# A change to a kernel

A Trainium2 kernel in raw Bass. Each change is traced through the code before it is run; then its result is given, and at the end why.

## The inputs

The reference program's inputs, by name, type and shape:

~~~text
x: float32 [50000, 128]
src: int32 [25000]
dst: int32 [25000]
edge_attr_32: float32 [25000, 32]
L0_gnn_W1: float32 [128, 256]
L0_gnn_b1: float32 [256]
L0_gnn_Wf1: float32 [256, 256]
L0_gnn_bf1: float32 [256]
L0_gnn_Wf2: float32 [256, 256]
L0_gnn_bf2: float32 [256]
L0_gnn_W2: float32 [256, 128]
L0_gnn_b2: float32 [128]
L1_gnn_Wq: float32 [128, 128]
L1_gnn_bq: float32 [128]
L1_gnn_Wk: float32 [128, 128]
L1_gnn_bk: float32 [128]
L1_gnn_Wv: float32 [128, 128]
L1_gnn_bv: float32 [128]
L1_gnn_We: float32 [32, 128]
L1_gnn_Wskip: float32 [128, 128]
L1_gnn_bskip: float32 [128]
L1_gnn_W1: float32 [128, 128]
L1_gnn_b1: float32 [128]
L1_gnn_W2: float32 [128, 128]
L1_gnn_b2: float32 [128]
~~~

## The kernel

This version passes the check below. Parts that the changes do not touch are left out, as marked.

~~~python
import concourse.bass as bass
from concourse import mybir
F32 = mybir.dt.float32
F32R = mybir.dt.float32r
BF16 = mybir.dt.bfloat16
I32 = mybir.dt.int32
ALU = mybir.AluOpType
ACT = mybir.ActivationFunctionType
AX = mybir.AxisListType
P = 128
NODES, EDGES = 50000, 25000
D, H2 = 128, 256
HEADS, HC, ED = 4, 32, 32
TE = -(-EDGES // P)
TL = -(-(-(-NODES // P) - TE) // 8) * 8
# ... lines 16 to 23 left out
def skewed(eng, count, steps, ring=4):
    most = max(lag for lag, _ in steps)
    head = -(-(most + ring) // ring) * ring
    turns = (count - head) // ring
    def turn(t, residue):
        for lag, body in steps:
            j = t - lag
            if not isinstance(j, int) or 0 <= j < count:
                body(j, (residue - lag) % ring)
    if turns < 1:
        for t in range(count + most):
            turn(t, t % ring)
        return
    for t in range(head):
        turn(t, t % ring)
    end = head + ring * turns
    with eng.Fori(head, end - ring + 1, ring) as i:
        for c in range(ring):
            turn(i + c, c)
    for t in range(end, count + most):
        turn(t, t % ring)
# ... lines 45 to 48 left out
class Counts:
    def __init__(self):
        self.total = {}
    def phase(self, count, rates, ring=4):
        return Phase(self, count, rates, ring)
class Phase:
    def __init__(self, counts, count, rates, ring):
        self.counts, self.count, self.ring = counts, count, ring
# ... lines 57 to 65 left out
    def at(self, name, j, n=None):
        rate = self.rate[name]
        return j * rate + (self.base.get(name, 0) + (rate if n is None else n))
    def ring_at(self, name, j, s, back=0):
        rate = self.rate[name + "*"]
        return (j - s) * (rate // self.ring) + (self.base.get(name + str(s), 0) + rate * (1 - back))
# ... lines 72 to 106 left out
    def at(self, name, b, q, n=None):
        r = self.rates[name]
        own = r[q] if n is None else n
        late = sum(x for x, e in zip(r, self.early) if not e)
        if isinstance(b, int) and b == 0:
            return self.base.get(name, 0) + sum(x for x, e in zip(r[:q], self.early) if e) + own
        if isinstance(b, int) and b == self.blocks:
            before = sum(x for x, e in zip(r[:q], self.early) if not e)
        else:
            before = sum(r[:q])
        return b * sum(r) + (self.base.get(name, 0) - late + before + own)
# ... lines 118 to 132 left out
def gnn_kernel(nc, a, out):
    tensors = {}
    def sb(name, shape, dt=F32):
        return nc.alloc_sbuf_tensor(name, list(shape), dt)
# ... lines 137 to 142 left out
    S = Sems()
    counts = Counts()
# ... lines 145 to 157 left out
    ident = sb("ident", [P, P])
# ... lines 159 to 180 left out
    psum = [nc.alloc_psum_tensor(f"bank{i}", [P, 512], F32) for i in range(8)]
# ... lines 182 to 191 left out
def prepare(nc, a, S, counts, m):
    ident, lead, carry, psum = m["ident"], m["lead"], m["carry"], m["psum"]
    from contextlib import ExitStack
    ctx = ExitStack()
    def sb(name, shape, dt=F32):
        return ctx.enter_context(nc.sbuf_tensor(name, list(shape), dt))
    with ctx:
# ... lines 199 to 209 left out
        part = sb("part", [P, 1])
# ... lines 211 to 235 left out
        ph = counts.phase(turns, {"sums_in*": 16, "row_floats": 1, "sums_built": 1, "stored*": 16,
                                  "hot": 4, "counted": 4}, ring=2)
        NV = [0]
        with nc.Block() as block:
            @block.sync
            def _(sp):
# ... lines 242 to 245 left out
                for lo in (0, FILL):
                    sp.dma_start(m["x_tab"][lo:lo + SLOTS, :].rearrange("(p n) c -> p n c", p=P),
                                 zeros[:].unsqueeze(1).to_broadcast([P, TE, XW])).then_inc(S["cleared"], 16)
# ... lines 249 to 255 left out
                def store(j, s):
                    sp.wait_ge(S["sums_built"], ph.at("sums_built", j))
                    sp.dma_start(m["sum_tab"][bass.ds(j * 4, 4), :, :].rearrange("t p f -> p t f"),
                                 sums[:, s, :, :]).then_inc(S["stored%d" % s], 16)
                skewed(sp, turns, [(0, rows), (1, store)], ring=2)
                for s in range(2):
                    sp.wait_ge(S["stored%d" % s], ph.ring_end("stored", s))
                sp.wait_ge(S["cleared"], 48)
            @block.gpsimd
            def _(pool):
# ... lines 266 to 268 left out
                nc.gpsimd.memset(ident[:], 0.0).then_inc(S["filled"], 1)
# ... lines 270 to 285 left out
            def _(dve):
# ... lines 287 to 308 left out
                def floats(j, s):
                    dve.wait_ge(S["sums_in%d" % s], ph.ring_at("sums_in", j, s))
                    if not isinstance(j, int) or j >= 2:
                        dve.wait_ge(S["stored%d" % s], ph.ring_at("stored", j, s, back=1))
# ... lines 313 to 343 left out
        with nc.Block() as block:
# ... lines 345 to 402 left out
            def _(pe):
# ... lines 404 to 411 left out
                for k in range(4):
                    w = TN // 4
                    nc.tensor.transpose(psum[7][0:w, k * P:(k + 1) * P], pos_f[:, k * w:(k + 1) * w],
                                        ident[:]).then_inc(S["pos_turned"], 1)
# ... lines 416 to 426 left out
        with nc.Block() as block:
            @block.sync
            def _(sp):
                def load(j, s):
                    if not isinstance(j, int) or j >= 4:
                        sp.wait_ge(S["scattered%d" % s], px.ring_at("scattered", j, s, back=1))
                    sp.dma_start(x_in[:, s, :, 0:D], a["x"].rearrange("(t p) c -> p t c", p=P)[:, bass.ds(j * 4, 4), :]
                                 ).then_inc(S["own_in%d" % s], 16)
                skewed(sp, turns, [(0, load)])
            @block.vector
            def _(dve):
                def fill(j, s):
                    if not isinstance(j, int) or j >= 4:
                        dve.wait_ge(S["scattered%d" % s], px.ring_at("scattered", j, s, back=1))
# ... lines 441 to 446 left out
            def _(pool):
                def scatter(j, s):
                    pool_wait(pool, S["x_row"], px.at("x_row", j), S["apart"])
                    pool_wait(pool, S["own_in%d" % s], px.ring_at("own_in", j, s), S["apart"])
# ... lines 451 to 460 left out
    def at(index, t):
        return bass.IndirectOffsetOnAxis(ap=index[:, t:t + 1], axis=0)
# ... lines 463 to 496 left out
def split_weights(nc, a, S, m):
    parts = [("w1", 1, H2, "L0_gnn_W1"), ("wf1", 2, H2, "L0_gnn_Wf1"), ("wf2", 2, H2, "L0_gnn_Wf2"),
             ("w2", 2, D, "L0_gnn_W2")]
    with nc.sbuf_tensor("b_rest", [P, H2], F32) as b_rest:
        with nc.Block() as block:
            @block.sync
            def _(sp):
# ... lines 504 to 506 left out
                for name, key, width in (("b1", "L0_gnn_b1", H2), ("bf1", "L0_gnn_bf1", H2),
                                         ("bf2", "L0_gnn_bf2", H2), ("b2", "L0_gnn_b2", D)):
                    sp.dma_start(m[name][:], a[key].partition_broadcast(P)).then_inc(S["biases_in"], 16)
                sp.wait_ge(S["biases_in"], 64)
            @block.scalar
            def _(act):
# ... lines 513 to 515 left out
                last.then_inc(S["w_hi"], 1)
                act.wait_ge(S["biases_in"], 64)
                nc.scalar.activation(m["bf2_parts"][:], m["bf2"][:], ACT.Copy).then_inc(S["b_hi"], 1)
            @block.vector
            def _(dve):
                dve.wait_ge(S["weights_in"], 64)
                dve.wait_ge(S["w_hi"], 1)
# ... lines 523 to 533 left out
                nc.vector.tensor_scalar(b_rest[:], b_rest[:], m["ident"][:, 1:2], None, ALU.mult
                                        ).then_inc(S["b_split"], 1)
# ... lines 536 to 538 left out
def product(nc, out, hi, lo, w_hi, w_lo, ks, bias=None):
    n, last = 0, None
# ... lines 541 to 545 left out
        last = nc.tensor.matmul(out, bias[0][:], bias[1][:], start=False, stop=True)
# ... lines 547 to 549 left out
        last = nc.tensor.matmul(out, x(k), w[:, k, :], start=(k == 0), stop=(k == ks - 1))
    return last
def local_pass(nc, a, S, counts, m):
    from contextlib import ExitStack
    ctx = ExitStack()
    def sb(name, shape, dt=F32):
        return ctx.enter_context(nc.sbuf_tensor(name, list(shape), dt))
# ... lines 557 to 564 left out
    psum, ident = m["psum"], m["ident"]
    v = nc.vector
    split_weights(nc, a, S, m)
    with ctx:
# ... lines 569 to 577 left out
        x_hi = sb("lx_hi", [P, 4, 2, H2], F32R)
        x_lo = sb("lx_lo", [P, 4, 2, H2], F32R)
# ... lines 580 to 608 left out
        ph = StaggerPhase(counts, blocks, early, rates)
# ... lines 610 to 634 left out
        def bank(b, q):
# ... lines 636 to 639 left out
        with nc.Block() as block:
# ... lines 641 to 678 left out
            def _(sp):
                def load(b, q, odd):
# ... lines 681 to 686 left out
                    sp.dma_start(x_in[:, h, :, :], m["x_tab"].rearrange("(t p) c -> p t c", p=P)[:, tiles(b, q), :]
                                 ).then_inc(S[f"own_in{h}"], 16)
# ... lines 689 to 714 left out
                for odd in range(2):
                    for g in range(G):
                        h = odd * G + g
                        sp.wait_ge(S[f"stored{h}"], counts.total[f"stored{h}"])
                        sp.wait_ge(S[f"stored_too{h}"], counts.total[f"stored_too{h}"])
            @block.tensor
            def _(pe):
                def turn(b, q, odd):
                    c, h = layer[q], odd * G + group[q]
                    if c == 0:
                        pe.wait_ge(S[f"own_in{h}"], landed(f"own_in{h}", block_of(b, q), odd, 1, 1))
# ... lines 726 to 728 left out
                    if prev:
                        pe.wait_ge(S["low"], ph.at("low", *prev))
# ... lines 731 to 735 left out
                    last.then_inc(S["turned"], 1)
                def multiply(b, q, odd):
                    c, n = layer[q], bank(b, q)
                    pe.wait_ge(S["high"], ph.at("high", b, q))
                    pe.wait_ge(S["low"], ph.at("low", b, q))
# ... lines 741 to 751 left out
                    last.then_inc(S["product"], 1)
                staggered(pe, blocks, Q, early, [(0, turn), (2, multiply)])
            @block.scalar
            def _(act):
                def high(b, q, odd):
                    n = H2 if layer[q] == 0 else 2 * H2
                    k = bank(b, q)
                    act.wait_ge(S["turned"], ph.at("turned", b, q))
                    prev = ph.back(b, q, 4)
                    if prev:
                        act.wait_ge(S["product"], ph.at("product", *prev))
                    nc.scalar.activation(x_hi[:, k].rearrange("p k n -> p (k n)")[:, 0:n], psum[k][:, 0:n],
                                         ACT.Copy).then_inc(S["high"], 1)
# ... lines 765 to 797 left out
            def _(dve):
# ... lines 799 to 807 left out
                def low(b, q, odd):
                    n = H2 if layer[q] == 0 else 2 * H2
                    k = bank(b, q)
                    dve.wait_ge(S["high"], ph.at("high", b, q))
                    v.tensor_tensor(x_lo[:, k].rearrange("p k n -> p (k n)")[:, 0:n], psum[k][:, 0:n],
                                    x_hi[:, k].rearrange("p k n -> p (k n)")[:, 0:n].bitcast(F32),
                                    ALU.subtract).then_inc(S["low"], 1)
# ... lines 815 to 834 left out
                def take(b, q, odd):
# ... lines 836 to 838 left out
                    stored = [0, 2, 4, 6, 8, 9] if store_class(c) == 0 else [1, 3, 5, 7]
                    at, blk = stored.index(c), block_of(b, q)
                    name = out_name(h, store_class(c))
                    if at > 0:
                        dve.wait_ge(S[name], landed(name, blk, odd, len(stored), at))
                    elif not isinstance(blk, int) or blk >= 2:
                        dve.wait_ge(S[name], landed(name, blk - 2, odd, len(stored), len(stored)))
                    if kind[c] == "end":
# ... lines 847 to 851 left out
                        dve.wait_ge(S["product"], ph.at("product", b, q))
                        v.scalar_tensor_tensor(out, y, b_scale, rest[:, h, :, :], ALU.mult, ALU.add
                                               ).then_inc(S["taken"], 1)
                    elif kind[c] == "last":
                        dve.wait_ge(S["rest_set"], ph.at("rest_set", b, q))
                        dve.wait_ge(S["product"], ph.at("product", b, q))
# ... lines 858 to 867 left out
                    else:
                        if c == 0:
                            v.tensor_copy(m["node_of"][:, tiles(b, q)], x_in[:, h, :, D])
                        dve.wait_ge(S["product"], ph.at("product", b, q))
# ... lines 872 to 877 left out
    def sb(name, shape, dt=F32):
        t = ctx.enter_context(nc.sbuf_tensor(name, list(shape), dt))
        m[name] = t
        return t
# ... lines 882 to 907 left out
def coupled_stage(nc, S, counts, m, kind, r, source, target, others):
    first, mid, end, final = (kind == k for k in ("first", "mid", "end", "last"))
    normed = first or mid
    rooted = normed or final
    pairs = TE // 2
# ... lines 913 to 916 left out
    v, psum, ident = nc.vector, m["psum"], m["ident"]
    own, rows, sums, y, u, rest = (m[n] for n in ("c_own", "c_rows", "c_sums", "y", "c_u", "c_rest"))
    xt, ss, inv = (m[n] for n in ("c_xt", "c_ss", "c_inv"))
# ... lines 920 to 922 left out
    ph = counts.phase(pairs, {
        "gathered*": 32, "own_in*": 16, "sums_in*": 16,
        "others_in*": 16 * len(others), "scaled": 2 if first else 0, "carried": 2, "summed": 2,
        "own_scaled": 1 if first else 0, "u_set": 1, "turned": 1, "copied": 1,
        "product": 1, "taken": 1, "rest_set": n_rest, "squared": 1 if normed else 0,
        "chain": 2 if final else 0, "clamped": 1 if rooted else 0,
# ... lines 929 to 931 left out
    def past(j, n):
        return not isinstance(j, int) or j >= n
# ... lines 934 to 937 left out
    with nc.Block() as block:
        @block.sync
        def _(sp):
            def load(j, s):
# ... lines 942 to 947 left out
                if first:
                    sp.dma_start(own[:, s, :, 0:XW], tiles(m["xo_tab"], j, XW)).then_inc(S[f"own_in{s}"], 16)
                else:
                    sp.dma_start(own[:, s, :, :], tiles(source, j, H2)).then_inc(S[f"own_in{s}"], 16)
# ... lines 952 to 963 left out
        def _(pool):
            def gather(j, s):
# ... lines 966 to 968 left out
                for i in range(2):
# ... lines 970 to 973 left out
                    ).then_inc(S[f"gathered{s}"], 16)
# ... lines 975 to 987 left out
        def _(pe):
            def add_up(i):
                def step(j, s):
                    pe.wait_ge(S["carried"], ph.at("carried", j, i + 1))
                    if i == 0:
                        pe.wait_ge(S[f"sums_in{s}"], ph.ring_at("sums_in", j, s))
# ... lines 994 to 998 left out
            def turn(j, s):
                pe.wait_ge(S["u_set"], ph.at("u_set", j))
                if past(j, 2):
                    pe.wait_ge(S["copied"], ph.at("copied", j - 2))
# ... lines 1003 to 1006 left out
                last.then_inc(S["turned"], 1)
            def multiply(j, s):
                pe.wait_ge(S["copied"], ph.at("copied", j))
# ... lines 1010 to 1014 left out
                last.then_inc(S["product"], 1)
            skewed(pe, pairs, [(0, add_up(0)), (2, turn), (0, add_up(1)), (3, multiply)])
        @block.scalar
        def _(act):
            n = ks * H2
            def copy(j, s):
                act.wait_ge(S["turned"], ph.at("turned", j))
                if past(j, 2):
                    act.wait_ge(S["product"], ph.at("product", j - 2))
                nc.scalar.activation(xt[:, s % 2].rearrange("p k n -> p (k n)")[:, 0:n], psum[2 + s % 2][:, 0:n],
                                     ACT.Copy).then_inc(S["copied"], 1)
# ... lines 1026 to 1039 left out
            def store(j, s):
                act.wait_ge(S[done], ph.at(done, j))
                act.dma_start(tiles(target, j, wout), y[:, s, :, 0:wout]).then_inc(S[f"stored{s}"], 16)
# ... lines 1043 to 1049 left out
            for s in range(4):
                act.wait_ge(S[f"stored{s}"], ph.ring_end("stored", s))
        @block.vector
        def _(dve):
# ... lines 1054 to 1057 left out
            def carry_on(i):
                p0 = (0, 96)[i]
                def step(j, s):
                    if i == 0:
                        dve.wait_ge(S[f"gathered{s}"], ph.ring_at("gathered", j, s))
# ... lines 1063 to 1077 left out
                    v.scalar_tensor_tensor(rows[p0:p0 + 32, s, i, 0:win], before,
                                           m["carry"][p0:p0 + 32, bass.ds(j * 2 + i, 1)],
# ... lines 1080 to 1082 left out
            def add_own(j, s):
                dve.wait_ge(S["summed"], ph.at("summed", j))
                dve.wait_ge(S[f"own_in{s}"], ph.ring_at("own_in", j, s))
                if past(j, 2):
                    dve.wait_ge(S["turned"], ph.at("turned", j - 2))
                if first:
                    v.tensor_copy(dinv[:, bass.ds(j * 2, 2)], own[:, s, :, D + 1])
                    v.tensor_copy(m["node_of"][:, bass.ds(j * 2, 2)], own[:, s, :, D])
                    root_deg, least = (m[n][:, bass.ds(j * 2, 2)] for n in ("c_root_deg", "c_least"))
# ... lines 1092 to 1100 left out
                for i in range(2):
                    last = v.scalar_tensor_tensor(
                        u[:, s % 2, i, 0:win], psum[s % 2][:, i * win:(i + 1) * win],
                        m["lead"][:, bass.ds(j * 2 + i, 1)],
                        u[:, s % 2, i, 0:win] if first else own[:, s, i, :], ALU.mult, ALU.add)
                last.then_inc(S["u_set"], 1)
            def add_rest(j, s):
                dve.wait_ge(S[f"others_in{s}"], ph.ring_at("others_in", j, s))
# ... lines 1109 to 1113 left out
                if final:
                    rest_step(v.tensor_tensor(pr[:, :, 0:D], zs[0][:, s, :, 0:D],
                                              m["b2"][:].unsqueeze(1).to_broadcast([P, 2, D]), ALU.add))
# ... lines 1117 to 1120 left out
                else:
                    rest_step(v.tensor_scalar(pr, zs[3][:, s, :, :], -1 / 3, None, ALU.mult))
                    for n, c in enumerate((1 / 3, 2 / 3, 0.5)):
                        dve.wait_ge(S["rest_set"], ph.at("rest_set", j, count[0]))
                        rest_step(v.scalar_tensor_tensor(pr, zs[n][:, s, :, :], c, pr, ALU.mult, ALU.add))
                if end:
                    dve.wait_ge(S["rest_set"], ph.at("rest_set", j, count[0]))
                    for i in range(2):
                        last = v.scalar_tensor_tensor(pr[:, i, :], m[f"bf2_{r}"][:], dinv[:, bass.ds(j * 2 + i, 1)],
                                                      pr[:, i, :], ALU.mult, ALU.add)
                    last.then_inc(S["rest_set"], 1)
            def take(j, s):
                bank, pr = psum[4 + s % 2], rest[:, s % 2, :, :]
                if past(j, 4):
                    dve.wait_ge(S[f"stored{s}"], ph.ring_at("stored", j, s, back=1))
                if normed:
                    dve.wait_ge(S["product"], ph.at("product", j))
                    for i in range(2):
                        last = v.scalar_tensor_tensor(y[:, s, i, :], bank[:, i * H2:(i + 1) * H2],
                                                      dinv[:, bass.ds(j * 2 + i, 1)], m[{"first": "b1", "mid": "bf1"}[kind]][:],
# ... lines 1141 to 1144 left out
                dve.wait_ge(S["product"], ph.at("product", j))
                by = scale_ if end else dinv
                for i in range(2):
                    last = v.scalar_tensor_tensor(y[:, s, i, 0:wout], bank[:, i * wout:(i + 1) * wout],
                                                  by[:, bass.ds(j * 2 + i, 1)], pr[:, i, 0:wout], ALU.mult, ALU.add)
# ... lines 1150 to 1157 left out
                        last = v.bn_aggr(m["c_mv"][:, s, i, :], m["stats"][:, s, i, :])
                    last.then_inc(S["chain"], 1)
            def clamp(j, s):
                if final:
                    dve.wait_ge(S["chain"], ph.at("chain", j))
                    v.tensor_scalar(ss[:, s, :], m["c_mv"][:, s, :, 1], LN_EPS, None, ALU.add
                                    ).then_inc(S["clamped"], 1)
                else:
                    dve.wait_ge(S["squared"], ph.at("squared", j))
                    if first:
                        dve.wait_ge(S["rows_known"], ph.at("rows_known", j))
                    v.tensor_tensor(ss[:, s, :], ss[:, s, :], m["c_least"][:, bass.ds(j * 2, 2)], ALU.max
                                    ).then_inc(S["clamped"], 1)
            def normalise(j, s):
                dve.wait_ge(S["inverted"], ph.at("inverted", j))
                for i in range(2):
                    last = v.tensor_scalar(y[:, s, i, 0:D], y[:, s, i, 0:D], m["c_mv"][:, s, i, 0:1],
                                           inv[:, s, i:i + 1], ALU.subtract, ALU.mult)
                last.then_inc(S["done"], 1)
            steps = [(0, carry_on(0)), (1, add_own), (0, carry_on(1)), (4, take)]
            if not normed:
                steps.insert(1, (4, add_rest))
            if rooted:
                steps.insert(len(steps) - 1, (5, clamp))
            if final:
                steps.append((ready, normalise))
            skewed(dve, pairs, steps)
def attention(nc, a, S, counts, m):
    from contextlib import ExitStack
    ctx = ExitStack()
    def sb(name, shape, dt=F32):
        t = ctx.enter_context(nc.sbuf_tensor(name, list(shape), dt))
        m[name] = t
        return t
# ... lines 1192 to 1198 stand in the diff
        sb("b_skip", [P, 1])
        sb("b_up", [P, 1])
        sb("b_down", [P, 1])
        sb("neg_half", [P, 2])
        scores(nc, a, S, counts, m)
        shares_beside_far(nc, a, S, counts, m)
        finish_coupled(nc, S, counts, m)
def scores(nc, a, S, counts, m):
    from contextlib import ExitStack
    ctx = ExitStack()
    def sb(name, shape, dt=F32):
# ... lines 1210 to 1223 stand in the diff
        al = sb("a_al", [P, 4, 2, HEADS])
        with nc.Block() as block:
            @block.sync
# ... lines 1227 to 1236 stand in the diff
                for name, key in (("b_skip", "bskip"), ("b_up", "b1"), ("b_down", "b2")):
# ... lines 1238 to 1246 stand in the diff
                                 values[:, s, :, :]).then_inc(S[f"stored{s}"], 16)
# ... lines 1248 to 1254 stand in the diff
                def gather(j, s):
                    if past(j, 4):
                        pool_wait(pool, S["turned"], ph.at("turned", j - 4), S["apart"])
                        pool_wait(pool, S[f"gathered{s}"], ph.ring_at("gathered", j, s, back=1), S["apart"])
                    for n, which in enumerate((m["src_row"], m["dst_row"])):
                        for i in range(2):
                            t = j * 2 + i
                            pool.indirect_dma_start(
                                out=rows[:, s, n * 2 + i, :], out_offset=None, in_=m["x1_tab"],
                                in_offset=bass.IndirectOffsetOnAxis(ap=which[:, t:t + 1], axis=0)
                            ).then_inc(S[f"gathered{s}"], 16)
                for j in range(pairs):
# ... lines 1267 to 1295 stand in the diff
            def _(act):
                def copy(j, s):
# ... lines 1298 to 1304 stand in the diff
                        act.wait_ge(S[f"stored{s}"], ph.ring_at("stored", j, s, back=1))
                    for i in range(2):
                        last = nc.scalar.activation(values[:, s, i, :], psum[2 + 2 * (s % 2) + i][:, D:2 * D], ACT.Copy)
                    last.then_inc(S["values"], 1)
                    if past(j, 2):
                        act.wait_ge(S["weighed"], ph.at("weighed", j - 2))
                    for i in range(2):
# ... lines 1312 to 1321 stand in the diff
                        last = v.tensor_tensor(weighed[:, s % 2, i, :], psum[2 + 2 * (s % 2) + i][:, 0:D],
                                               query[:, s % 2, i, :], ALU.mult)
                    last.then_inc(S["weighed"], 1)
                    dve.wait_ge(S["weighed"], ph.at("weighed", j))
                    v.tensor_reduce(al[:, s, :, :].rearrange("p i h -> p (i h)"),
                                    weighed[:, s % 2, :, :].rearrange("p i (h c) -> p (i h) c", c=HC),
                                    AX.X, ALU.add).then_inc(S["alpha"], 1)
# ... lines 1329 to 1335 stand in the diff
            if 0 <= t - start < count:
                body(t - start)
def shares_beside_far(nc, a, S, counts, m):
    from contextlib import ExitStack
    ctx = ExitStack()
    def sb(name, shape, dt=F32):
        return ctx.enter_context(nc.sbuf_tensor(name, list(shape), dt))
    far, pairs, half = TL // 2, TE // 2, TE // 2
    BEGIN = 18
    total = max(far + 8, BEGIN + pairs + 8)
    wide = D + HEADS
    w = SLOTS // 32
    v, psum, ident = nc.vector, m["psum"], m["ident"]
    fp = counts.phase(far, {"far_in*": 16, "others_in*": 16, "turned": 1,
                            "copied": 1, "skip": 1, "skip_set": 1, "up": 1, "up_set": 1, "down": 1,
                            "down_set": 1, "sum": 1, "back": 1, "y": 1, "stats": 2, "var": 1,
                            "inverse": 1, "done": 1, "scattered*": 32})
    ph = counts.phase(pairs, {"own_in*": 16, "sums_in*": 16, "weighed": 1, "carried": 2, "summed": 2,
                              "den": 3, "shared": 1, "stored*": 16})
    x1 = m["x1_tab"].rearrange("(t p) c -> p t c", p=P)
    def by_tile(line, odd):
        return line.rearrange("h (j o p) -> j o h p", o=2, p=P)[:, odd, :, :]
    with ctx:
        ids_i = sb("r_ids_i", [P, 3, w], I32)
        ids = sb("r_ids", [P, 3, w])
        starts = sb("r_starts", [P, w])
        ends = sb("r_ends", [P, w])
        al = sb("r_al", [P, w])
        up_to = sb("r_up_to", [P, w])
        run_max = sb("run_max", [P, w])
        pair = sb("r_pair", [P, 2])
        row = sb("r_row", [2, P])
        row0 = sb("r_row0", [1, 3, P + 1])
        side = sb("r_side", [P, 2])
# ... lines 1370 to 1379 left out
        xt = sb("fl_xt", [P, 2, 2 * P])
# ... lines 1381 to 1389 left out
        with nc.Block() as block:
            @block.sync
            def _(sp):
# ... lines 1393 to 1418 left out
                def load(j):
# ... lines 1420 to 1422 left out
                    sp.dma_start(v_in[:, s, :, :], m["v_tab"].rearrange("(t p) c -> p t c", p=P)[:, j * 2:j * 2 + 2, :]
                                 ).then_inc(S[f"own_in{s}"], 16)
                    sp.dma_start(sums[:, s, :, :], m["sum_tab"][j * 2:j * 2 + 2, :, :].rearrange("t p f -> p t f")
                                 ).then_inc(S[f"sums_in{s}"], 16)
                def store(j):
                    sp.wait_ge(S["shared"], ph.at("shared", j))
                    sp.dma_start(m["agg_tab"].rearrange("(t p) c -> p t c", p=P)[:, j * 2:j * 2 + 2, :],
                                 agg[:, j % 4, :, :]).then_inc(S[f"stored{j % 4}"], 16)
                def far_load(j):
                    s = j % 4
                    if j >= 4:
                        sp.wait_ge(S["turned"], fp.at("turned", j - 4))
# ... lines 1435 to 1441 left out
                in_turns(total, [(0, far, far_load), (0, 1, ids_load), (2, 1, line_store), (3, 1, line_load),
                                 (7, 1, row_move(0)), (11, 1, row_move(1)), (14, 1, max_store), (15, 1, max_load),
                                 (BEGIN - 2, pairs, load), (BEGIN + 4, pairs, store), (5, far, far_again)])
                for s in range(4):
                    sp.wait_ge(S[f"stored{s}"], ph.ring_end("stored", s))
            @block.gpsimd
            def _(pool):
# ... lines 1449 to 1452 left out
                def scatter(j):
                    pool.wait_ge(S["done"], fp.at("done", j))
                    for i in range(2):
                        t = TE + j * 2 + i
                        pool.indirect_dma_start(
                            out=m["out"], in_=y[:, j % 4, i, :], in_offset=None,
                            out_offset=bass.IndirectOffsetOnAxis(ap=m["node_of"][:, t:t + 1], axis=0),
# ... lines 1460 to 1464 left out
            def _(pe):
                def alpha_turn(_):
                    for odd in range(2):
                        for h in range(HEADS):
                            last = nc.tensor.transpose(psum[odd][0:half, h * P:(h + 1) * P], m["alpha"][:, odd::2, h],
                                                       ident[:])
                    last.then_inc(S["r_alpha"], 1)
                def pair_turn(d):
                    def step(_):
                        pe.wait_ge(S["r_pair"], d + 1)
                        nc.tensor.transpose(psum[0][0:2, 0:P], pair[:], ident[:]).then_inc(S["r_turned"], 1)
                    return step
                def side_turn(d):
                    def step(_):
                        pe.wait_ge(S["r_side"], d + 1)
                        nc.tensor.transpose(psum[1][:, 0:1], row0[0:1, 2, 0:P], ident[0:1, 0:1]).then_inc(S["r_back"], 1)
# ... lines 1481 to 1490 left out
                def add_up(i):
                    def step(j):
                        s = j % 4
                        pe.wait_ge(S["carried"], ph.at("carried", j, i + 1))
                        if i == 0:
                            pe.wait_ge(S[f"sums_in{s}"], ph.ring_at("sums_in", j, s))
# ... lines 1497 to 1501 left out
                def turn(j):
                    s = j % 4
                    pe.wait_ge(S[f"far_in{s}"], fp.ring_at("far_in", j, s))
                    if j >= 1:
                        pe.wait_ge(S["copied"], fp.at("copied", j - 1))
# ... lines 1507 to 1509 left out
                    last.then_inc(S["turned"], 1)
                def skip_(j):
                    pe.wait_ge(S["copied"], fp.at("copied", j))
# ... lines 1513 to 1541 left out
            def _(act):
                def line_copy(_):
                    act.wait_ge(S["r_alpha"], 1)
                    nc.scalar.activation(lines[:, 0, :, :].rearrange("j h p -> j (h p)"), psum[0][0:half, 0:HEADS * P],
                                         ACT.Copy).then_inc(S["r_lined"], 1)
# ... lines 1547 to 1550 left out
                def copy(j):
                    act.wait_ge(S["turned"], fp.at("turned", j))
                    if j >= 2:
                        act.wait_ge(S["skip"], fp.at("skip", j - 2))
                    nc.scalar.activation(xt[:, j % 2, :], psum[2][:, 0:2 * P], ACT.Copy
                                         ).then_inc(S["copied"], 1)
# ... lines 1557 to 1577 left out
            def _(dve):
# ... lines 1579 to 1598 left out
                def blocks(d):
                    def step(_):
                        gate, values, result = of(d)
# ... lines 1602 to 1606 left out
                        v.tensor_reduce(pair[:, 1:2], gate[:], AX.X, ALU.min).then_inc(S["r_pair"], 1)
# ... lines 1608 to 1628 left out
                def within(d):
                    def step(_):
                        gate, values, result = of(d)
# ... lines 1632 to 1643 left out
                def subtract(_):
                    dve.wait_ge(S["r_max_turned"], 1)
                    for odd in range(2):
                        v.tensor_tensor(m["alpha"][:, odd::2, :], m["alpha"][:, odd::2, :],
                                        psum[odd][:, 0:HEADS * half].rearrange("p (h j) -> p j h", h=HEADS),
                                        ALU.subtract).then_inc(S["r_less"], 1)
                def weigh(j):
# ... lines 1651 to 1653 left out
                    dve.wait_ge(S[f"own_in{s}"], ph.ring_at("own_in", j, s))
# ... lines 1655 to 1660 left out
                    v.tensor_copy(rows[:, s, :, D:wide], m["alpha"][:, j * 2:j * 2 + 2, :]).then_inc(S["weighed"], 1)
                def carry_on(i):
                    p0 = (0, 96)[i]
                    def step(j):
                        s = j % 4
                        dve.wait_ge(S["weighed"], ph.at("weighed", j))
# ... lines 1667 to 1680 left out
                def divide(j):
                    s = j % 4
                    dve.wait_ge(S["summed"], ph.at("summed", j))
                    if j >= 4:
                        dve.wait_ge(S[f"stored{s}"], ph.ring_at("stored", j, s, back=1))
                    bank = psum[s % 2][:, 0:2 * wide].rearrange("p (i n) -> p i n", i=2)
                    v.tensor_scalar(den[:, s, :, :], bank[:, :, D:wide], DEN_EPS, None, ALU.add).then_inc(S["den"], 1)
# ... lines 1688 to 1705 left out
                def norm(j):
                    s = j % 4
                    dve.wait_ge(S["back"], fp.at("back", j))
                    dve.wait_ge(S[f"others_in{s}"], fp.ring_at("others_in", j, s))
                    if j >= 4:
                        dve.wait_ge(S[f"scattered{s}"], fp.ring_at("scattered", j, s, back=1))
# ... lines 1712 to 1736 left out
def finish_coupled(nc, S, counts, m):
    from contextlib import ExitStack
    ctx = ExitStack()
    def sb(name, shape, dt=F32):
        return ctx.enter_context(nc.sbuf_tensor(name, list(shape), dt))
    pairs = TE // 2
    v, psum, ident = nc.vector, m["psum"], m["ident"]
    ph = counts.phase(pairs, {"own_in*": 16, "sums_in*": 16, "others_in*": 16, "turned": 1,
                              "copied": 1, "skip": 1, "skip_set": 1, "up": 1, "up_set": 1, "down": 1,
                              "down_set": 1, "sum": 1, "back": 1, "y": 1, "stats": 2, "var": 1,
                              "inverse": 1, "done": 1, "scattered*": 32})
    def past(j, n):
        return not isinstance(j, int) or j >= n
    with ctx:
# ... lines 1751 to 1753 left out
        xt = sb("fc_xt", [P, 2, 2 * P])
# ... lines 1755 to 1765 left out
        with nc.Block() as block:
            @block.sync
            def _(sp):
                def load(j, s):
                    if past(j, 4):
                        sp.wait_ge(S["skip"], ph.at("skip", j - 4))
                    sp.dma_start(x_in[:, s, :, :], x1[:, bass.ds(j * 2, 2), :]).then_inc(S[f"own_in{s}"], 16)
                    sp.dma_start(agg[:, s, :, :], m["agg_tab"].rearrange("(t p) c -> p t c", p=P)[
                        :, bass.ds(j * 2, 2), :]).then_inc(S[f"sums_in{s}"], 16)
# ... lines 1775 to 1797 left out
            def _(pe):
                def turn(j, s):
                    pe.wait_ge(S[f"own_in{s}"], ph.ring_at("own_in", j, s))
                    if past(j, 2):
                        pe.wait_ge(S["copied"], ph.at("copied", j - 2))
                    for i in range(2):
                        last = nc.tensor.transpose(psum[s % 2][:, i * P:(i + 1) * P], x_in[:, s, i, :], ident[:])
                    last.then_inc(S["turned"], 1)
                def skip_(j, s):
                    pe.wait_ge(S["copied"], ph.at("copied", j))
# ... lines 1808 to 1811 left out
                    pe.wait_ge(S[f"sums_in{s}"], ph.ring_at("sums_in", j, s))
# ... lines 1813 to 1858 left out
            def _(dve):
                def copy(j, s):
                    dve.wait_ge(S["turned"], ph.at("turned", j))
                    if past(j, 2):
                        dve.wait_ge(S["skip"], ph.at("skip", j - 2))
                    v.tensor_copy(xt[:, s % 2, :], psum[s % 2][:, 0:2 * P]).then_inc(S["copied"], 1)
# ... lines 1865 to 1870 left out
                def norm(j, s):
                    dve.wait_ge(S["back"], ph.at("back", j))
                    dve.wait_ge(S[f"others_in{s}"], ph.ring_at("others_in", j, s))
                    if past(j, 4):
                        dve.wait_ge(S[f"scattered{s}"], ph.ring_at("scattered", j, s, back=1))
# ... lines 1876 to 1912 left out
        "edge_attr": np.concatenate([tiles(attr, 0).reshape(SLOTS, ED), np.ones((SLOTS, 1), attr.dtype)], 1).T,
# ... lines 1914 to 1926 left out
~~~

## The check

Each version is built for the chip and then run in the instruction-level simulator with its race detector on. The run must end, and the outputs must be finite and agree with the reference within bounds. A version can fail by a data race, a semaphore race, a deadlock, NaN or inf, wrong values, a read of memory that it has not written, or a refusal by the build. The simulator fills memory that was never written with NaN and refuses most reads of bytes that still belong to an earlier tile.

## Change 1, to the kernel above

~~~diff
--- before.py
+++ after.py
@@ -1192,7 +1192,6 @@
     with ctx:
         sb("alpha", [P, TE, HEADS])
         sb("w_kvq", [P, 3 * D])
-        sb("w_edge", [ED + 1, 3 * D])
         sb("w_skip", [P, D])
         sb("w_up", [P, D])
         sb("w_down", [P, D])
@@ -1210,14 +1209,27 @@
         return ctx.enter_context(nc.sbuf_tensor(name, list(shape), dt))
     pairs = TE // 2
     v, psum, ident = nc.vector, m["psum"], m["ident"]
-    ph = counts.phase(pairs, {"gathered*": 64, "own_in*": 16, "turned": 1, "copied": 1,
-                              "product": 1, "query": 1, "values": 1, "weighed": 1, "alpha": 1, "stored*": 16})
+    ph = counts.phase(pairs, {"gathered*": 64, "own_in*": 48, "turned": 1, "copied": 1,
+                              "product": 1, "query": 1, "values": 1, "weighed": 1, "alpha": 1, "stored*": 16,
+                              "low": 1, "edge_high": 1, "edge_low": 1})
     def past(j, n):
         return not isinstance(j, int) or j >= n
     with ctx:
         rows = sb("a_rows", [P, 4, 4, D])
-        edge = sb("a_edge", [ED + 1, 4, 2 * P])
-        xt = sb("a_xt", [P, 2, 4 * P])
+        K = 3 * ED + 2
+        edge = sb("a_edge", [3 * ED, 4, 2 * P])
+        edge_parts = sb("a_edge_parts", [K, 4, 2 * P], F32R)
+        w_edge = sb("a_w_edge", [K, 3 * D])
+        w_edge_most = sb("a_w_edge_most", [K, 3 * D])
+        w_edge_hi = sb("a_w_edge_hi", [K, 3 * D], F32R)
+        w_edge_lo = sb("a_w_edge_lo", [K, 3 * D])
+        w_edge_parts = sb("a_w_edge_parts", [K, 3 * D], F32R)
+        w_hi = sb("a_w_hi", [P, 3 * D], F32R)
+        w_lo = sb("a_w_lo", [P, 3 * D], F32R)
+        is_rest = sb("a_is_rest", [P, 1])
+        not_rest = sb("a_not_rest", [P, 1])
+        x_hi = sb("a_x_hi", [P, 2, 4 * P], F32R)
+        x_lo = sb("a_x_lo", [P, 2, 4 * P], F32R)
         query = sb("a_q", [P, 2, 2, D])
         values = sb("a_v", [P, 4, 2, D])
         weighed = sb("a_w", [P, 2, 2, D])
@@ -1227,10 +1239,13 @@
             def _(sp):
                 for n, key in enumerate(("Wk", "Wv", "Wq")):
                     sp.dma_start(m["w_kvq"][:, n * D:(n + 1) * D], a["L1_gnn_" + key]).then_inc(S["a_weights"], 16)
+                sp.wait_ge(S["a_zeros"], 1)
                 for n in range(2):
-                    sp.dma_start(m["w_edge"][0:ED, n * D:(n + 1) * D], a["L1_gnn_We"]).then_inc(S["a_weights"], 16)
+                    for part in range(3):
+                        sp.dma_start(w_edge[part * ED:(part + 1) * ED, n * D:(n + 1) * D], a["L1_gnn_We"]
+                                     ).then_inc(S["a_weights"], 16)
                 for n, key in enumerate(("bk", "bv", "bq")):
-                    sp.dma_start(m["w_edge"][ED:ED + 1, n * D:(n + 1) * D], a["L1_gnn_" + key].unsqueeze(0)
+                    sp.dma_start(w_edge[3 * ED:K, n * D:(n + 1) * D], a["L1_gnn_" + key].partition_broadcast(2)
                                  ).then_inc(S["a_weights"], 16)
                 for name, key in (("w_skip", "Wskip"), ("w_up", "W1"), ("w_down", "W2")):
                     sp.dma_start(m[name][:], a["L1_gnn_" + key]).then_inc(S["a_weights"], 16)
@@ -1238,9 +1253,10 @@
                     sp.dma_start(m[name][:], a["L1_gnn_" + key].unsqueeze(1)).then_inc(S["a_weights"], 16)
                 def load(j, s):
                     if past(j, 4):
-                        sp.wait_ge(S["product"], ph.at("product", j - 4))
-                    sp.dma_start(edge[:, s, :], a["edge_attr"][:, bass.ds(j * (2 * P), 2 * P)]
-                                 ).then_inc(S[f"own_in{s}"], 16)
+                        sp.wait_ge(S["edge_low"], ph.at("edge_low", j - 4))
+                    for part in range(3):
+                        sp.dma_start(edge[part * ED:(part + 1) * ED, s, :],
+                                     a["edge_attr"][0:ED, bass.ds(j * (2 * P), 2 * P)]).then_inc(S[f"own_in{s}"], 16)
                 def store(j, s):
                     sp.wait_ge(S["values"], ph.at("values", j))
                     sp.dma_start(m["v_tab"].rearrange("(t p) c -> p t c", p=P)[:, bass.ds(j * 2, 2), :],
@@ -1248,7 +1264,7 @@
                 skewed(sp, pairs, [(0, load), (5, store)])
                 for s in range(4):
                     sp.wait_ge(S[f"stored{s}"], ph.ring_end("stored", s))
-                sp.wait_ge(S["a_weights"], 224)
+                sp.wait_ge(S["a_weights"], 288)
             @block.gpsimd
             def _(pool):
                 nc.gpsimd.memset(m["neg_half"][:], -0.5).then_inc(S["a_constants"], 1)
@@ -1267,29 +1283,30 @@
                     gather(j, j % 4)
             @block.tensor
             def _(pe):
-                pe.wait_ge(S["a_weights"], 224)
-                pe.wait_ge(S["a_zeros"], 1)
+                pe.wait_ge(S["a_split"], 5)
                 def turn(j, s):
                     pe.wait_ge(S[f"gathered{s}"], ph.ring_at("gathered", j, s))
                     if past(j, 2):
-                        pe.wait_ge(S["copied"], ph.at("copied", j - 2))
+                        pe.wait_ge(S["low"], ph.at("low", j - 2))
                     for i in range(4):
                         last = nc.tensor.transpose(psum[s % 2][:, i * P:(i + 1) * P], rows[:, s, i, :], ident[:])
                     last.then_inc(S["turned"], 1)
                 def multiply(j, s):
-                    pe.wait_ge(S["copied"], ph.at("copied", j))
-                    pe.wait_ge(S[f"own_in{s}"], ph.ring_at("own_in", j, s))
+                    pe.wait_ge(S["low"], ph.at("low", j))
+                    pe.wait_ge(S["edge_low"], ph.at("edge_low", j))
                     if past(j, 2):
                         pe.wait_ge(S["values"], ph.at("values", j - 2))
                         pe.wait_ge(S["weighed"], ph.at("weighed", j - 2))
                     for i in range(2):
                         bank = psum[2 + 2 * (s % 2) + i]
-                        nc.tensor.matmul(bank[:, 0:3 * D], edge[:, s, i * P:(i + 1) * P], m["w_edge"][:],
+                        nc.tensor.matmul(bank[:, 0:3 * D], edge_parts[:, s, i * P:(i + 1) * P], w_edge_parts[:],
                                          start=True, stop=False)
-                        nc.tensor.matmul(bank[:, 0:2 * D], xt[:, s % 2, i * P:(i + 1) * P], m["w_kvq"][:, 0:2 * D],
-                                         start=False, stop=False)
-                        last = nc.tensor.matmul(bank[:, 2 * D:3 * D], xt[:, s % 2, (2 + i) * P:(3 + i) * P],
-                                                m["w_kvq"][:, 2 * D:3 * D], start=False, stop=True)
+                        for x, w in ((x_hi, w_hi), (x_hi, w_lo), (x_lo, w_hi)):
+                            nc.tensor.matmul(bank[:, 0:2 * D], x[:, s % 2, i * P:(i + 1) * P], w[:, 0:2 * D],
+                                             start=False, stop=False)
+                        for n, (x, w) in enumerate(((x_hi, w_hi), (x_hi, w_lo), (x_lo, w_hi))):
+                            last = nc.tensor.matmul(bank[:, 2 * D:3 * D], x[:, s % 2, (2 + i) * P:(3 + i) * P],
+                                                    w[:, 2 * D:3 * D], start=False, stop=(n == 2))
                     last.then_inc(S["product"], 1)
                 skewed(pe, pairs, [(0, turn), (1, multiply)])
             @block.scalar
@@ -1298,7 +1315,12 @@
                     act.wait_ge(S["turned"], ph.at("turned", j))
                     if past(j, 2):
                         act.wait_ge(S["product"], ph.at("product", j - 2))
-                    nc.scalar.activation(xt[:, s % 2, :], psum[s % 2][:], ACT.Copy).then_inc(S["copied"], 1)
+                    nc.scalar.activation(x_hi[:, s % 2, :], psum[s % 2][:], ACT.Copy).then_inc(S["copied"], 1)
+                def edge_high(j, s):
+                    act.wait_ge(S[f"own_in{s}"], ph.ring_at("own_in", j, s))
+                    if past(j, 4):
+                        act.wait_ge(S["product"], ph.at("product", j - 4))
+                    nc.scalar.activation(edge_parts[0:3 * ED, s, :], edge[:, s, :], ACT.Copy).then_inc(S["edge_high"], 1)
                 def take(j, s):
                     act.wait_ge(S["product"], ph.at("product", j))
                     if past(j, 4):
@@ -1312,10 +1334,41 @@
                         last = nc.scalar.activation(query[:, s % 2, i, :], psum[2 + 2 * (s % 2) + i][:, 2 * D:3 * D],
                                                     ACT.Copy, scale=HC ** -0.5)
                     last.then_inc(S["query"], 1)
-                skewed(act, pairs, [(0, copy), (1, take)])
+                act.wait_ge(S["a_weights"], 288)
+                nc.scalar.activation(w_hi[:], m["w_kvq"][:], ACT.Copy).then_inc(S["a_high"], 1)
+                nc.scalar.activation(w_edge_hi[:], w_edge[:], ACT.Copy).then_inc(S["a_high"], 1)
+                skewed(act, pairs, [(0, edge_high), (0, copy), (1, take)])
             @block.vector
             def _(dve):
-                v.memset(m["w_edge"][0:ED, 2 * D:3 * D], 0.0).then_inc(S["a_zeros"], 1)
+                v.memset(w_edge[0:3 * ED, 2 * D:3 * D], 0.0).then_inc(S["a_zeros"], 1)
+                v.tensor_reduce(is_rest[:], ident[:, 2 * ED:3 * ED], AX.X, ALU.add).then_inc(S["a_split"], 1)
+                dve.wait_ge(S["a_split"], 1)
+                v.tensor_tensor(is_rest[:], is_rest[:], ident[:, K - 1:K], ALU.add).then_inc(S["a_split"], 1)
+                dve.wait_ge(S["a_split"], 2)
+                v.tensor_scalar(not_rest[:], is_rest[:], -1.0, 1.0, ALU.mult, ALU.add).then_inc(S["a_split"], 1)
+                for s in range(4):
+                    v.tensor_scalar(edge_parts[3 * ED:K, s, :].rearrange("p (i c) -> p i c", c=P),
+                                    ident[3 * ED:K, :].unsqueeze(1).to_broadcast([2, 2, P]), 0.0, 1.0,
+                                    ALU.mult, ALU.add)
+                dve.wait_ge(S["a_weights"], 288)
+                dve.wait_ge(S["a_high"], 2)
+                dve.wait_ge(S["a_split"], 3)
+                v.tensor_tensor(w_lo[:], m["w_kvq"][:], w_hi[:].bitcast(F32), ALU.subtract)
+                v.tensor_tensor(w_edge_lo[:], w_edge[:], w_edge_hi[:].bitcast(F32), ALU.subtract)
+                v.tensor_scalar(w_edge_most[:], w_edge_hi[:].bitcast(F32), not_rest[0:K, :], None, ALU.mult
+                                ).then_inc(S["a_split"], 1)
+                dve.wait_ge(S["a_split"], 4)
+                v.scalar_tensor_tensor(w_edge_parts[:], w_edge_lo[:], is_rest[0:K, :], w_edge_most[:], ALU.mult, ALU.add
+                                       ).then_inc(S["a_split"], 1)
+                def low(j, s):
+                    dve.wait_ge(S["copied"], ph.at("copied", j))
+                    v.tensor_tensor(x_lo[:, s % 2, :], psum[s % 2][:], x_hi[:, s % 2, :].bitcast(F32), ALU.subtract
+                                    ).then_inc(S["low"], 1)
+                def edge_low(j, s):
+                    dve.wait_ge(S["edge_high"], ph.at("edge_high", j))
+                    mid = edge_parts[ED:2 * ED, s, :]
+                    v.tensor_tensor(mid, edge[ED:2 * ED, s, :], mid.bitcast(F32), ALU.subtract
+                                    ).then_inc(S["edge_low"], 1)
                 def weigh(j, s):
                     dve.wait_ge(S["query"], ph.at("query", j))
                     for i in range(2):
@@ -1329,7 +1382,7 @@
                 def keep(j, s):
                     dve.wait_ge(S["alpha"], ph.at("alpha", j))
                     v.tensor_copy(m["alpha"][:, bass.ds(j * 2, 2), :], al[:, s, :, :])
-                skewed(dve, pairs, [(1, weigh), (3, keep)])
+                skewed(dve, pairs, [(0, edge_low), (0, low), (1, weigh), (3, keep)])
 def in_turns(total, steps):
     for t in range(total):
         for start, count, body in steps:
~~~

### Trace

1. The diff, in order.
- `attention`: `w_edge` leaves `m`.
- `scores` phase: `own_in*` goes from 16 to 48; `low`, `edge_high`, `edge_low` join at rate 1.
- Buffers: `edge` becomes [96, 4, 256]; new `edge_parts` [98, 4, 256] F32R, five `w_edge*` tensors, `w_hi`/`w_lo`, `is_rest`/`not_rest`; `xt` is replaced by `x_hi`/`x_lo`.
- SP: a wait on `a_zeros`, three copies of `We` and of `edge_attr`, bias on two rows, 288 for 224.
- PE: waits on `a_split` 5, `low` and `edge_low`; seven matmuls per bank.
- ACT: two weight copies, `edge_high`, and `copy` into `x_hi`.
- DVE: mask set-up, weight splits, `low`, `edge_low`.

2. Constants against counts. `a_weights`: 3 (Wk, Wv, Wq) + 2×3 (We) + 3 (biases) + 3 weights + 3 columns = 18 DMAs, 18×16 = 288. The former 3+2+3+3+3 = 14 gave 224. `a_split` receives: reduce 1, add 2, `not_rest` 3, `w_edge_most` 4, `w_edge_parts` 5; PE waits for 5. `a_high` receives 2 from ACT, and DVE waits for 2. Each final value is the full total, so no subset of increments can meet those waits.

3. `own_in` arithmetic. `ring_at` gives `(j - s) * (rate // self.ring)`: 48//4 = 12. For j=0: base+48. For j=4, s=0: 48+48 = 96. For j=97, s=1: 96×12+48 = 1200, which is 25 visits of 48. Can a later load's increments satisfy an earlier wait? `load(4)` first waits `edge_low` of j=0; that followed `edge_high(0)`, which waited for all 48. The two groups never overlap.

4. Does the arithmetic of the edge product hold? `ident[:, 64:96]` summed per row is 1 on partitions 64..95; adding column 97 makes `is_rest` 1 also on 97. So `w_edge_parts` rows are: 0..31 high, 32..63 high, 64..95 rest, 96 bias high, 97 bias rest. `edge_parts` rows are: 0..31 high, 32..63 rest after `edge_low`, 64..95 high, 96..97 one. The sum is hi·hi + lo·hi + hi·lo + bias. The missing rest·rest term is second order. The node product uses the same three pairings. The third column block must be zero on rows 0..95, and the memset covers `w_edge[0:3 * ED, 2 * D:3 * D]`.

5. First writers. `w_edge`: rows 0..95, columns 0..255 by six DMAs; columns 256..383 by memset; rows 96..97, all 384 columns, by three `partition_broadcast(2)` DMAs. All 98 rows are full before ACT reads, since `act.wait_ge(S["a_weights"], 288)` includes DMAs that SP issued after the `a_zeros` wait. `edge_parts[96:98]` is written for all four slots by DVE before the instruction that brings `a_split` to 5. `w_lo` and `w_edge_lo` carry no increment; DVE is strict FIFO, and their successors on that engine carry values 4 and 5. The DVE read of `w_edge_lo` comes after `dve.wait_ge(S["a_split"], 4)`, raised by a later instruction. The Trainium skill says a DVE read-after-write needs a semaphore or an intervening op; both stand here. The in-place add on `is_rest` follows wait 1, and `not_rest` follows wait 2. `w_edge_most` follows wait 3.

6. Operand legality. Partition starts are 0, 32 and 96. `edge_low` has two SBUF inputs, `edge[32:64]` and `mid`, both starting in quadrant 1, so the quadrant hazard is absent. The pointer scalars `not_rest[0:K]` and `is_rest[0:K]` start in quadrant 0 with their tensors. `low` takes one input from PSUM and one from SBUF, within the one-PSUM-input limit. Matmul operands are F32R on both sides, start at partition 0, contract 98 or 128 rows, and each output is at most 384 fp32, inside one 2 KiB bank. The ones write views `[2, 2, 128]` on both sides. Every F32R operand is written by an engine as F32R; no DMA casts.

7. PSUM accumulation. `start=True` covers columns 0..383, clearing the bits and setting all 384. The three products on 0..255 and three on 256..383 use `start=False`, hence add. `stop` on the last has no effect on data, so each bank gets its seven contributions in range.

8. Does `turn(j)` overwrite a bank still being read? Bank `s % 2` is read by ACT `copy` and then DVE `low`, which waits `copied`. `turn(2)` waits `low` at 0; `turn(50)` waits `low` at 48. Both readers are done, and ACT and DVE read in sequence, so no collision arises.

9. Does `low(j)` overwrite `x_lo` while PE reads it? It has no wait on `product`. It waits `copied` at j, whose ACT instruction waited `product` at j-2. For j=2, PE finished both banks of j=0 first. `x_hi` has the same guard; its DVE reader `low(0)` precedes `multiply(0)`, which waits `low`. The suspicion closes on `act.wait_ge(S["product"], ph.at("product", j - 2))`.

10. The edge ring. `load(4)` rewrites `edge` slot 0 after `edge_low(0)`, which followed ACT's read in `edge_high(0)`. `edge_high(4)` rewrites `edge_parts` slot 0 after `product(0)`, which needed `edge_low(0)`; PE and DVE are clear. DVE reads `edge` without waiting on `own_in`, but `edge_high(j)` waited on it. The initial ones on rows 96..97 and `edge_high`'s rows 0..95 are disjoint in partitions.

11. Can the new order deadlock? Trip t: ACT does `edge_high(t)`, `copy(t)`, `take(t-1)`; DVE does `edge_low(t)`, `low(t)`, `weigh(t-1)`, `keep(t-3)`; PE does `turn(t)`, `multiply(t-1)`. At t=0 `edge_high` needs the load, `copy` needs `turned`, and `turn(0)` needs the gather. At t=1 `copy(1)` needs `turn(1)`, which stands before `multiply(0)`; `multiply(0)` needs `low(0)` from trip 0. At t=2 `copy(2)` needs `product(0)`, PE trip 1. `take(4)` needs `stored(0)`, on SP trip 5 after `load(5)`, which needs only `edge_low(1)`. No cycle. Prologue: SP waits for the DVE memset, ACT for SP, DVE for ACT, PE for DVE; also one direction.

12. Loop edges. For 98 pairs ACT and DVE have head 8, 22 turns, end 96, then the tail. SP has lag 5, head 12, and its first in-loop store is j=7. Symbolic j is at least 4 wherever `past` returns true, so guards match.

13. Space and names. `scores` grows by 27144 - 9728 = 17416 bytes per partition; the resident total is in left-out lines, so no sum can be formed. `low` is reused from `local_pass`, and `ph.at` starts from the carried base; the bookkeeping lines are left out, as for `turned` and `product`, which are reused likewise. No printed line still reads `m["w_edge"]`.

14. Weighing. No fault was found. The riskiest new access is `low(j)` writing `x_lo` with no direct wait on PE; it is closed by the `product` wait in `copy`. Residual risk is in unseen space and semaphore bookkeeping. The forecast is a pass.

Verdict before the run: it passes the check (chance of passing: 85 in 100).

### Result

The version passed the check. It also gave the right result on a Trainium2 chip.

## Why change 1 passed

A near version failed with a data race:

~~~text
RaceCondition: Single-core race (core 0)
READ(a_not_rest) without proper synchronization with prior op WRITE(a_not_rest) which is DVE instruction #14103, but this READ is only synchronized with DVE instructions through #14102.
Prior Instruction I-41880 : DVE TensorScalarPtr wait:S[a_split]>=2 out=[dt.float32@a_not_rest_set:[[1, 128], [1, 1]]] in=[dt.float32@a_is_rest_set:[[1, 128], [1, 1]], -1, 1] op0=AluOpType.mult reverse0=False op1=AluOpType.add reverse1=False apply_transpose=False is_tensor_scalar_addr=False is_scalar_tensor_tensor=False is_tensor_tensor_scan=False negate_second_output=False 
[cut]
~~~

From that version to this one:

~~~diff
--- before.py
+++ after.py
@@ -1221,4 +1221,5 @@
         edge_parts = sb("a_edge_parts", [K, 4, 2 * P], F32R)
         w_edge = sb("a_w_edge", [K, 3 * D])
+        w_edge_most = sb("a_w_edge_most", [K, 3 * D])
         w_edge_hi = sb("a_w_edge_hi", [K, 3 * D], F32R)
         w_edge_lo = sb("a_w_edge_lo", [K, 3 * D])
@@ -1283,5 +1284,5 @@
             @block.tensor
             def _(pe):
-                pe.wait_ge(S["a_split"], 4)
+                pe.wait_ge(S["a_split"], 5)
                 def turn(j, s):
                     pe.wait_ge(S[f"gathered{s}"], ph.ring_at("gathered", j, s))
@@ -1345,5 +1346,5 @@
                 v.tensor_tensor(is_rest[:], is_rest[:], ident[:, K - 1:K], ALU.add).then_inc(S["a_split"], 1)
                 dve.wait_ge(S["a_split"], 2)
-                v.tensor_scalar(not_rest[:], is_rest[:], -1.0, 1.0, ALU.mult, ALU.add)
+                v.tensor_scalar(not_rest[:], is_rest[:], -1.0, 1.0, ALU.mult, ALU.add).then_inc(S["a_split"], 1)
                 for s in range(4):
                     v.tensor_scalar(edge_parts[3 * ED:K, s, :].rearrange("p (i c) -> p i c", c=P),
@@ -1352,10 +1353,11 @@
                 dve.wait_ge(S["a_weights"], 288)
                 dve.wait_ge(S["a_high"], 2)
+                dve.wait_ge(S["a_split"], 3)
                 v.tensor_tensor(w_lo[:], m["w_kvq"][:], w_hi[:].bitcast(F32), ALU.subtract)
                 v.tensor_tensor(w_edge_lo[:], w_edge[:], w_edge_hi[:].bitcast(F32), ALU.subtract)
-                v.tensor_scalar(w_edge[:], w_edge_hi[:].bitcast(F32), not_rest[0:K, :], None, ALU.mult
+                v.tensor_scalar(w_edge_most[:], w_edge_hi[:].bitcast(F32), not_rest[0:K, :], None, ALU.mult
                                 ).then_inc(S["a_split"], 1)
-                dve.wait_ge(S["a_split"], 3)
-                v.scalar_tensor_tensor(w_edge_parts[:], w_edge_lo[:], is_rest[0:K, :], w_edge[:], ALU.mult, ALU.add
+                dve.wait_ge(S["a_split"], 4)
+                v.scalar_tensor_tensor(w_edge_parts[:], w_edge_lo[:], is_rest[0:K, :], w_edge_most[:], ALU.mult, ALU.add
                                        ).then_inc(S["a_split"], 1)
                 def low(j, s):
~~~

The most fragile place is the new mask `not_rest`, which DVE writes and later reads as a pointer scalar. Here its write ends in `.then_inc(S["a_split"], 1)`, bringing the count to 3. `dve.wait_ge(S["a_split"], 3)` stands before the read in `v.tensor_scalar(w_edge_most[:], ... not_rest[0:K, :]`.

The near version had neither. Its write carried no increment, and DVE's last `a_split` wait before the read was for 2. The message says exactly that: the write is DVE #14103, the read is synchronized only through #14102. It names the writing instruction, I-41880. The reader's own line is cut, so it is likely the `v.tensor_scalar(w_edge[:], ...)`, the one printed reader.

The rule comes from the message: program order on DVE does not order a write before a later DVE read; a wait or an explicit drain must cover the write. The skill page agrees that DRAIN does not make this safe, but counts one intervening DVE op as enough on trn2. Six ops lay between (four fills of ones, `w_lo`, `w_edge_lo`), so page and checker part there; no chip result is shown for the near version.

The extra increment moves the later counts to 4 and 5, and PE's wait moves to 5 with them.

The trace in hindsight. The forecast was right. Step 5 decided it: "`w_edge_most` follows wait 3" closes the very read that raced in the near version, though in few words. Step 14 put the greatest risk at `low(j)` instead; that guard holds as traced. Recounted and agreeing: 18 DMAs for 288, 1200 at j=97, heads 8 and 12, 22 turns, 17416 bytes of growth. Step 13 rested on left-out lines for space and the semaphore bases; the pass settles both for this build and simulator run, and the right result on the chip bears out the values.

To carry over. When set-up work on VectorE makes a mask that a later VectorE instruction reads, check that the write's own increment, or that of a later compute instruction on that engine, is waited for before the read, or that an explicit drain stands between, and that every later wait on that semaphore was raised to match.
